# A change to a kernel

A Trainium2 kernel in Tile for eight cores. Each change is traced through the code before it is run; then its result is given, and at the end why.

## The inputs

From the reference program:

~~~python
kernel_name = 'mk_decoder_preln_d1_seqx_r4_9e4102'
~~~

The reference program's inputs, by name, type and shape, before any split over the cores:

~~~text
x: bfloat16 [4, 512, 512]
ctx_2048: bfloat16 [4, 512, 512]
L0_attn_W_qkv: bfloat16 [8192, 512]
L0_attn_W_z: bfloat16 [4096, 512]
L0_attn_W_b: bfloat16 [32, 512]
L0_attn_W_a: bfloat16 [32, 512]
L0_attn_conv_w: bfloat16 [8192, 1, 4]
L0_attn_dt_bias: bfloat16 [32]
L0_attn_A_log: bfloat16 [32]
L0_attn_norm_w: bfloat16 [128]
L0_attn_W_out: bfloat16 [512, 4096]
L0_ffn_w1: bfloat16 [2048, 512]
L0_ffn_w2: bfloat16 [512, 2048]
~~~

## The kernel

This version passes the check below. Parts that the changes do not touch are left out, as marked.

~~~python
import concourse.bass as bass
from concourse import mybir
F32 = mybir.dt.float32
BF = mybir.dt.bfloat16
F16 = mybir.dt.float16
I32 = mybir.dt.int32
ET = mybir.EngineType
AF = mybir.ActivationFunctionType
ALU = mybir.AluOpType
AX = mybir.AxisListType
PSUM = bass.MemoryType.PSUM
DRAM = bass.MemoryType.DRAM
GRP = [list(range(8))]
def input_shard_spec():
    bt = ("core_a", "core_b")
    al = ("core_a", "core_b", "hbm")
    return {
        "x": (bt, None, None),
        "ctx_2048": (bt, None, None),
        "L0_attn_W_z": ("hbm", None),
        "L0_attn_W_b": ("hbm", None),
        "L0_attn_W_a": ("hbm", None),
# ... lines 23 to 28 left out
DBG = None
def dump(nc, name, ap):
    if DBG is not None and name in DBG:
        nc.sync.dma_start(out=DBG[name][:], in_=ap)
def bc(ap, axis, n):
    u = ap.unsqueeze(axis)
    sh = list(u.shape)
    sh[axis] = n
    return u.broadcast_to(sh)
def kernel(tc, ins, outs):
# ... lines 39 to 44 left out
    V, A, P, G, S = nc.vector, nc.scalar, nc.tensor, nc.gpsimd, nc.sync
    from contextlib import ExitStack
    with ExitStack() as st:
        cst = st.enter_context(tc.tile_pool(name="cst", bufs=1))
        fx = st.enter_context(tc.tile_pool(name="fx", bufs=1))
        ov = st.enter_context(tc.tile_pool(name="ov", bufs=1))
        ps_pool = st.enter_context(tc.tile_pool(name="ps", bufs=8, space=PSUM))
        dr = st.enter_context(tc.tile_pool(name="dr", bufs=1, space=DRAM))
        def ps(shape, dt=F32):
            return ps_pool.tile(shape, dt, tag="ps", name="ps")
# ... lines 55 to 61 left out
        xt = ov.tile([128, 4, 512], BF, name="xt", offset=0)
        for i in range(4):
            S.dma_start(out=xt[:, i, :], in_=x[0, i * 128:(i + 1) * 128, :])
        wabT = ov.tile([128, 4, 32], BF, name="wabT", offset=7168)
        S.dma_start_transpose(out=wabT[:, :, 0:16], in_=ins["L0_attn_W_a"][:, :])
        S.dma_start_transpose(out=wabT[:, :, 16:32], in_=ins["L0_attn_W_b"][:, :])
        def wpiece(src):
            t = ov.tile([128, 4, 512], BF, name="wst", tag="wst", bufs=4, offset=7680)
            S.dma_start_transpose(out=t[:], in_=src)
            return t
# ... lines 72 to 76 left out
        def need(i):
            if i < 12 and i not in pieces:
                pieces[i] = wpiece(wsrc[i])
        vecs = cst.tile([1, 32], BF, name="vecs")
        S.dma_start(out=vecs[:, 0:16], in_=ins["L0_attn_dt_bias"][:].unsqueeze(0))
        S.dma_start(out=vecs[:, 16:32], in_=ins["L0_attn_A_log"][:].unsqueeze(0))
        cwn = ov.tile([32, 512], BF, name="cwn", offset=6144)
        cwf = cw[:, :, :].rearrange("(r c) o k -> r (c o k)", c=128)
        S.dma_start(out=cwn[0:8, :], in_=cwf[bass.ds(shalf * 8, 8), :])
        S.dma_start(out=cwn[8:16, :], in_=cwf[bass.ds(shalf * 8 + 16, 8), :])
        S.dma_start(out=cwn[16:32, :], in_=cwf[bass.ds(shalf * 16 + 32, 16), :])
        need(0)
        nwc = cst.tile([128, 1], BF, name="nwc")
        S.dma_start(out=nwc[:], in_=ins["L0_attn_norm_w"][:].unsqueeze(1))
        need(1)
        w1, w2 = ins["L0_ffn_w1"], ins["L0_ffn_w2"]
        w1n = ov.tile([128, 2, 512], BF, name="w1n", offset=83712)
        S.dma_start(out=w1n[:], in_=w1[:, :].rearrange("(a p) f -> p a f", p=128))
        w2n = ov.tile([64, 2048], BF, name="w2n", offset=85760)
        S.dma_start(out=w2n[:], in_=w2[:, :])
        need(2)
        need(3)
        WoT = fx.tile([128, 16, 512], BF, name="WoT")
        S.dma_start_transpose(out=WoT[:], in_=Wo[:, :])
        ident = cst.tile([128, 128], BF, name="ident")
        G.memset(ident[:], 0.0)
        G.affine_select(out=ident[:], in_=ident[:], compare_op=ALU.not_equal, fill=1.0, base=0,
                        pattern=[[-1, 128]], channel_multiplier=1)
        nhalf = cst.tile([128, 4], F32, name="nhalf")
        G.memset(nhalf[:], -0.5)
        istk = cst.tile([128, 64], BF, name="istk")
# ... lines 108 to 111 left out
        istk2 = cst.tile([128, 64], BF, name="istk2")
        G.tensor_scalar(istk2[:], istk[:], 2.0, None, op0=ALU.mult)
        u128 = cst.tile([128, 128], F32, name="u128")
# ... lines 115 to 117 left out
        onesf = cst.tile([128, 128], F32, name="onesf")
        G.memset(onesf[:], 1.0)
        strict = cst.tile([128, 128], BF, name="strict")
# ... lines 121 to 123 left out
        low = cst.tile([128, 128], BF, name="low")
# ... lines 125 to 127 left out
        sel = cst.tile([80, 16], BF, name="sel")
# ... lines 129 to 132 left out
        ones = cst.tile([128, 128], BF, name="ones")
        G.memset(ones[:], 1.0)
        small = st.enter_context(tc.tile_pool(name="small", bufs=4))
        def ln_stats(src_list, n):
            mv = small.tile([128, 4, 2], F32, name="mv")
            for i, s_ in enumerate(src_list):
                bs = small.tile([128, V.BN_STATS_DIM], F32, name="bs")
                V.bn_stats(bs[:], s_)
                V.bn_aggr(mv[:, i, :], bs[:])
            ve = small.tile([128, 4], F32, name="ve")
            V.tensor_scalar(ve[:, 0:n], mv[:, 0:n, 1], 1e-5, None, op0=ALU.add)
            rs = small.tile([128, 4], F32, name="rs")
            G.tensor_tensor(rs[:, 0:n], ve[:, 0:n], nhalf[:, 0:n], op=ALU.pow)
            return mv, rs
        def rsqrt_steps(dst, src, np_, n, pool, its):
            xh = pool.tile([128, n], F32, name="rqx", bufs=1)
            t = pool.tile([128, n], F32, name="rqt", bufs=1)
            V.tensor_scalar(dst.bitcast(I32), src.bitcast(I32), -0.5, 1597463007.0, op0=ALU.mult, op1=ALU.add)
            V.tensor_scalar(xh[0:np_, :], src, -0.5, None, op0=ALU.mult)
            for _ in range(its):
                V.tensor_tensor(t[0:np_, :], dst, dst, op=ALU.mult)
                V.tensor_tensor(t[0:np_, :], t[0:np_, :], xh[0:np_, :], op=ALU.mult)
                yield
                V.scalar_tensor_tensor(dst, t[0:np_, :], 1.5, dst, op0=ALU.add, op1=ALU.mult)
            yield
        hT = ov.tile([128, 4, 512], BF, name="hT", offset=24064)
        mv, rs = ln_stats([xt[:, i, :] for i in range(4)], 4)
        for i in range(4):
            xn = ov.tile([128, 512], BF, name="xn", tag="xn", bufs=2, offset=4096)
            V.tensor_scalar(xn[:], xt[:, i, :], mv[:, i, 0:1], rs[:, i:i + 1], op0=ALU.subtract, op1=ALU.mult)
            pt = ps([128, 4, 128], BF)
            for k in range(4):
                P.transpose(pt[:, k, :], xn[:, k * 128:(k + 1) * 128], ident[:])
            A.activation(hT[:, :, i * 128:(i + 1) * 128], pt[:], AF.Copy)
        pcw = ps([128, 4, 32], BF)
        for k in range(4):
            P.transpose(pcw[:, k, :], cwn[:, k::4], ident[0:32, 0:32])
        wcol = cst.tile([128, 4, 32], BF, name="wcol")
        V.tensor_copy(wcol[:], pcw[:])
        g = cst.tile([128, 64], F32, name="g")
        lnb = cst.tile([128, 64], F32, name="lnb")
        Gc = cst.tile([128, 2, 64], F32, name="Gc")
        ghl = cst.tile([80, 512], BF, name="ghl")
        G.memset(ghl[:], 0.0)
        eg = cst.tile([128, 64], F32, name="eg")
        egc = cst.tile([128, 64], F32, name="egc")
        gsl = cst.tile([128, 64], F32, name="gsl")
        ksl = cst.tile([128, 64], F32, name="ksl")
        kse = cst.tile([128, 64], F32, name="kse")
        Db = fx.tile([128, 4, 16, 128], BF, name="Db")
        dtm = ov.tile([128, 2, 4, 4, 128], F32, name="dtm", offset=98304)
        def gates():
# ... lines 185 to 191 left out
            vbc = cst.tile([128, 32], F32, name="vbc")
            V.tensor_copy(vbc[:, 0:16], pvec[:, 0:16])
            A.activation(vbc[:, 16:32], pvec[:, 16:32], AF.Exp)
            gx = ov.tile([128, 4, 32], F32, name="gx", offset=93952)
            V.tensor_tensor(gx[:, :, 0:16], pab[:, :, 0:16], bc(vbc[:, 0:16], 1, 4), op=ALU.add)
            V.tensor_scalar(gx[:, :, 16:32], pab[:, :, 16:32], -1.0, None, op0=ALU.mult)
            ga = ov.tile([128, 4, 32], F32, name="ga", offset=94464)
# ... lines 199 to 202 left out
            spl = ov.tile([128, 4, 32], F32, name="spl", offset=94976)
            V.scalar_tensor_tensor(spl[:], gx[:], 0.0, ga[:], op0=ALU.max, op1=ALU.add)
            V.scalar_tensor_tensor(g[:].rearrange("p (a h) -> p a h", a=4), spl[:, :, 0:16], -1.0,
                                   bc(vbc[:, 16:32], 1, 4), op0=ALU.mult, op1=ALU.mult)
# ... lines 207 to 216 left out
            gt32 = ov.tile([16, 512], F32, name="gt32", offset=78592)
            V.tensor_copy(gt32[:], pGT[:])
            V.tensor_copy(ghl[0:16, :], gt32[:])
            gr1 = ov.tile([16, 512], F32, name="gr1", offset=80640)
            V.tensor_tensor(gr1[:], gt32[:], ghl[0:16, :], op=ALU.subtract)
            gm16 = ov.tile([16, 512], BF, name="gm16", offset=82688)
# ... lines 223 to 230 left out
        def decay(tt):
            for q in range(4):
                pd = ps([128, 4, 128])
                P.matmul(pd[:], lhsT=ident[:], rhs=bc(low[:], 1, 4), start=True, stop=False)
                for hi in range(4):
                    h = q * 4 + hi
                    P.matmul(pd[:, hi, :], lhsT=sel[:, h:h + 1].broadcast_to([80, 128]),
                             rhs=ghl[:, tt * 128:tt * 128 + 128], start=False, stop=(hi == 3))
                c0 = tt * 16 + q * 4
                V.tensor_tensor(dtm[:, tt % 2, q, :, :], pd[:], bc(gsl[:, c0:c0 + 4], 2, 128), op=ALU.subtract)
                yield
        def decay_exps(pr_):
            for t_ in (2 * pr_, 2 * pr_ + 1):
                for hf in range(2):
                    A.activation(Db[:, t_, hf * 8:hf * 8 + 8, :].rearrange("p (a h) t -> p a h t", a=2),
                                 dtm[:, t_ % 2, 2 * hf:2 * hf + 2, :, :], AF.Exp)
        def gate_exps():
            A.activation(eg[:], Gc[:, 0, :], AF.Exp)
            A.activation(egc[:], Gc[:, 1, :], AF.Exp)
            A.activation(kse[:], ksl[:], AF.Exp)
        pay = ov.tile([128, 2048], BF, name="pay", offset=38912)
        pdr = dr.tile([128, 2048], BF, name="pdr")
        wdr = dr.tile([8, 128, 2048], BF, name="wdr")
        def quant(src, np_, n, sc, aoff, toff):
            sm = small.tile([128, 1], F32, name="qsm")
            V.tensor_reduce(sm[0:np_, :], src, axis=AX.X, op=ALU.add, apply_absolute_value=True)
            V.tensor_scalar(sc, sm[0:np_, :], 1.0 / n, 1e-5, op0=ALU.mult, op1=ALU.max)
            th = small.tile([128, 2], F32, name="qth")
            V.tensor_scalar(th[0:np_, 0:1], sc, 0.5, None, op0=ALU.mult)
            V.tensor_scalar(th[0:np_, 1:2], sc, -0.5, None, op0=ALU.mult)
            a = ov.tile([128, n], BF, name="qa%d" % aoff, offset=aoff)
            V.tensor_scalar(a[0:np_, :], src, th[0:np_, 1:2], None, op0=ALU.is_lt)
            t = ov.tile([128, n], BF, name="qt%d" % toff, offset=toff)
# ... lines 264 to 266 left out
        def wquant():
            for a_ in range(2):
                sc = small.tile([128, 1], F32, name="wsc")
                t = quant(w1n[:, a_, :], 128, 512, sc[:], 89856 + a_ * 2048, 90880 + a_ * 2048)
                yield
                yield
                pt = ps([128, 4, 128], BF)
                for k in range(4):
                    P.transpose(pt[:, k, :], t[:, k * 128:(k + 1) * 128], ident[:])
                A.activation(pay[:, 0:1024].rearrange("p (k c) -> p k c", k=4)[:, :, a_ * 128:(a_ + 1) * 128], pt[:], AF.Copy)
                yield
            sc2 = small.tile([128, 1], F32, name="wsc2")
# ... lines 279 to 282 left out
            for kg in range(4):
                pt = ps([128, 4, 64], BF)
                for kk in range(4):
                    k = kg * 4 + kk
                    P.transpose(pt[:, kk, :], t2[0:64, k * 128:(k + 1) * 128], ident[0:64, 0:64])
                A.activation(pay[:, 1024 + kg * 256:1024 + (kg + 1) * 256].rearrange("p (k c) -> p k c", k=4), pt[:], AF.Copy)
                yield
            S.dma_start(out=pdr[:], in_=pay[:])
            V.tensor_scalar(WoT[:].rearrange("p a b -> p (a b)"), WoT[:].rearrange("p a b -> p (a b)"), nwc[:], None,
                            op0=ALU.mult)
        kq = fx.tile([128, 8, 4, 256], BF, name="kq")
        vtok = fx.tile([128, 4, 16, 128], BF, name="vtok")
        def kk(j, tt):
            return kq[:, j, tt, 0:128]
        def qq(j, tt):
            return kq[:, j, tt, 128:256]
        kqp = [None, None]
        def pre_units(i, c, ct, res, dve_dg):
            w = pieces[i]
            pp = ps([128, 512])
            for k in range(4):
                P.matmul(pp[:], lhsT=w[:, k, c * 128:(c + 1) * 128], rhs=hT[:, k, :], start=(k == 0), stop=(k == 3))
            pre = ov.tile([128, 516], BF, name="pre", tag="pre", bufs=4, offset=28160)
            G.memset(pre[:, 0:4], 0.0)
            A.activation(pre[:, 4:516], pp[:], AF.Copy)
            dg = ov.tile([128, 4, 128], BF, name="dg", tag="dg", bufs=4, offset=34816)
            (V if dve_dg else G).tensor_tensor(dg[:], bc(ident[:], 1, 4), bc(wcol[:, :, ct], 2, 128), op=ALU.mult)
            res.append((pre, dg))
            yield
        def conv_qk(pre, dg, j, isk, sqs):
            pc = ps([128, 512])
            for k in range(4):
                P.matmul(pc[:], lhsT=dg[:, k, :], rhs=pre[:, k + 1:k + 513], start=(k == 0), stop=(k == 3))
            dst = kq[:, j, :, 0:128] if isk else kq[:, j, :, 128:256]
            A.activation(dst, pc[:].rearrange("p (a b) -> p a b", a=4), AF.Silu)
            sq = ov.tile([128, 4, 128], BF, name="sq", tag="sq", bufs=2, offset=32768)
            G.tensor_tensor(sq[:], dst, dst, op=ALU.mult)
            sqs.append((sq, j, isk))
            yield
        def norm_qk(sq, j, isk):
            sqf = sq[:].rearrange("p a b -> p (a b)")
            for tt in range(4):
                P.matmul(kqp[0 if isk else 1][:, tt, j:j + 1], lhsT=sqf[:, tt * 128:(tt + 1) * 128], rhs=ones[:, 0:1],
                         start=True, stop=True)
        def qk_stream(isk):
            res, sqs = [], []
            for n in range(8):
                i = (0 if isk else 2) + n // 4
                need(i)
                yield from pre_units(i, n % 4, n + (8 if isk else 0), res, isk)
                if n % 4 == 3:
                    need(i + 4)
# ... lines 335 to 343 left out
        def v_stream():
            res = []
            def conv(h):
                pre, dg = res[h]
                pc = ps([128, 4, 128])
                for tt in range(4):
                    for k in range(4):
                        s0 = tt * 128 + k + 1
                        P.matmul(pc[:, tt, :], lhsT=pre[:, s0:s0 + 128], rhs=dg[:, k, :],
                                 start=(k == 0), stop=(k == 3))
                A.activation(vtok[:, :, h, :], pc[:], AF.Silu)
                yield
            for h in range(16):
# ... lines 357 to 365 left out
        def z_stream():
            szh[0] = ov.tile([128, 16, 512], BF, name="sz", offset=98304)
            for h in range(16):
                i = 8 + h // 4
                need(i)
                w = pieces[i]
                c = h % 4
                pp = ps([128, 512])
                for k in range(4):
                    P.matmul(pp[:], lhsT=w[:, k, c * 128:(c + 1) * 128], rhs=hT[:, k, :], start=(k == 0), stop=(k == 3))
                A.activation(szh[0][:, h, :], pp[:], AF.Silu)
                yield
        n2 = cst.tile([128, 32], F32, name="n2")
        n1 = cst.tile([128, 32], F32, name="n1")
        ka = cst.tile([128, 32], F32, name="ka")
        ks = cst.tile([128, 64], F32, name="ks")
        skn = cst.tile([128, 64], F32, name="skn")
        q2e = cst.tile([128, 32], F32, name="q2e")
        def knorms():
            k2c = cst.tile([128, 32], F32, name="k2c")
            V.tensor_scalar(k2c[:], kqp[0][:].rearrange("p a b -> p (a b)"), 1e-24, None, op0=ALU.max)
            for _ in rsqrt_steps(n1[:], k2c[:], 128, 32, cst, 3):
                pass
            V.tensor_tensor(n2[:], n1[:], n1[:], op=ALU.mult)
            V.tensor_tensor(ka[:], k2c[:], n1[:], op=ALU.mult)
        def kscales():
            def v3(t):
                return t.rearrange("p (b e) -> p b e", e=2)
            V.scalar_tensor_tensor(v3(skn[:]), v3(eg[:]), -1.0, bc(n1[:], 2, 2), op0=ALU.mult, op1=ALU.mult)
            V.tensor_tensor(v3(ks[:]), v3(kse[:]), bc(n2[:], 2, 2), op=ALU.mult)
        That = [fx.tile([128, 16, 128], BF, name="That%d" % i) for i in range(4)]
        PB = [slice(0, 64), slice(64, 128)]
        def zero_that():
            for t_ in range(4):
                G.memset(That[t_][64:128, :, 0:64], 0.0)
        def kqpart(tt):
            for jg in range(2):
                KQ = ov.tile([128, 4, 128], BF, name="KM", tag="KM", bufs=4, offset=74496)
                pk = ps([128, 4, 128])
                for jj in range(4):
                    j = jg * 4 + jj
                    P.matmul(pk[:, jj, :], lhsT=kk(j, tt), rhs=qq(j, tt), start=True, stop=True)
                c0 = tt * 8 + jg * 4
                V.tensor_tensor(KQ[:], pk[:], bc(n2[:, c0:c0 + 4], 2, 128), op=ALU.mult)
                d_ = Db[:, tt, jg * 8:jg * 8 + 8, :].rearrange("p (j e) t -> p j e t", e=2)
                V.tensor_tensor(d_, bc(KQ[:], 2, 2), d_, op=ALU.mult)
                yield
        def newton(tt, hh):
            h0 = hh * 8
            KM = ov.tile([128, 4, 128], BF, name="KM", tag="KM", bufs=4, offset=74496)
            pk = ps([128, 4, 128])
            for jj in range(4):
                j = hh * 4 + jj
                P.matmul(pk[:, jj, :], lhsT=kk(j, tt), rhs=kk(j, tt), start=True, stop=True)
            for jj in range(4):
                j = hh * 4 + jj
                V.scalar_tensor_tensor(KM[:, jj, :], pk[:, jj, :], n2[:, tt * 8 + j:tt * 8 + j + 1],
                                       strict[:], op0=ALU.mult, op1=ALU.mult)
            Ao = ov.tile([128, 8, 64], BF, name="Ao", tag="Ao", bufs=3, offset=56064)
            U12 = ov.tile([128, 8, 64], BF, name="U12", tag="U12", bufs=6, offset=47872)
            for dst, rows, c0 in ((Ao, PB[0], 0), (Ao, PB[1], 64), (U12, PB[0], 64)):
                V.tensor_tensor(dst[rows, :, :].rearrange("p (j e) t -> p j e t", e=2), bc(KM[rows, :, c0:c0 + 64], 2, 2),
                                Db[rows, tt, h0:h0 + 8, c0:c0 + 64].rearrange("p (j e) t -> p j e t", e=2), op=ALU.mult)
            R = ov.tile([128, 8, 64], BF, name="R", tag="R", bufs=6, offset=59136)
            V.tensor_tensor(R[:], bc(istk[:], 1, 8), Ao[:], op=ALU.subtract)
            yield
            pt = ps([128, 8, 64])
            for hi in range(8):
                for a in PB:
                    P.matmul(pt[a, hi, :], lhsT=Ao[a, hi, :], rhs=istk[a, :], start=True, stop=True)
            At = ov.tile([128, 8, 64], BF, name="At", tag="At", bufs=5, offset=65280)
            V.tensor_tensor(At[:], pt[:], bc(istk[:], 1, 8), op=ALU.add)
            yield
            for it in range(5):
# ... lines 440 to 443 left out
                Z = ov.tile([128, 8, 64], BF, name="Z", tag="Z", bufs=4, offset=70400)
# ... lines 445 to 450 left out
                if it == 4:
# ... lines 452 to 454 left out
                    RT = ov.tile([128, 8, 64], BF, name="RT", tag="RT", bufs=2, offset=54016)
                    A.activation(RT[0:64, :, :], pT[0:64, :, :], AF.Copy)
                R = ov.tile([128, 8, 64], BF, name="R", tag="R", bufs=6, offset=59136)
                A.activation(R[:], pr[:], AF.Copy)
                yield
            ka_ = bc(ka[:, tt * 8 + hh * 4:tt * 8 + hh * 4 + 4], 2, 2)
            for rows, c0 in ((PB[0], 0), (PB[1], 64)):
                G.tensor_tensor(That[tt][rows, h0:h0 + 8, c0:c0 + 64].rearrange("p (j e) t -> p j e t", e=2),
# ... lines 463 to 478 left out
        def prep(tt):
            Ks = ov.tile([128, 16, 128], BF, name="Ks", tag="Ks", bufs=2, offset=78592)
            Kst[tt] = Ks
            for jg in range(2):
                pk = ps([128, 4, 128])
                for jj in range(4):
                    P.matmul(pk[:, jj, :], lhsT=kk(jg * 4 + jj, tt), rhs=ident[:], start=True, stop=True)
                c0 = tt * 16 + jg * 8
                V.tensor_tensor(Ks[:, jg * 8:jg * 8 + 8, :].rearrange("p (j e) c -> p j e c", e=2),
                                bc(pk[:], 2, 2),
                                bc(ks[:, c0:c0 + 8].rearrange("p (j e) -> p j e", e=2), 3, 128), op=ALU.mult)
                yield
        def step(gen):
            try:
                next(gen)
                return True
            except StopIteration:
                return False
        def seq(*gs):
            for g_ in gs:
                yield from g_
        with tc.manual_schedule(engines={ET.PE, ET.Activation, ET.DVE, ET.Pool}):
            kqp[0] = ps([128, 4, 8])
            ga_, kk_ = seq(gates(), decay(0), decay(1)), qk_stream(True)
            step(ga_)
            step(kk_)
            step(kk_)
            zero_that()
            while True:
                a_ = step(ga_)
                b_ = step(kk_)
                b_ = step(kk_) or b_
                if not (a_ or b_):
                    break
            gate_exps()
# ... lines 514 to 517 left out
            def fill_c():
                yield from qk_stream(False)
                V.tensor_scalar(q2e[:], kqp[1][:].rearrange("p a b -> p (a b)"), 1e-24, 1e-6, op0=ALU.max, op1=ALU.mult)
                yield from v_stream()
                yield from z_stream()
            def side():
# ... lines 524 to 527 left out
                for t_ in (0, 1, 2):
                    while newt_done[t_] < 2:
                        yield
                    yield from kqpart(t_)
                    if t_ < 2:
                        yield from prep(t_)
                while newt_done[3] < 2:
                    yield
                yield from kqpart(3)
# ... lines 537 to 545 left out
            rnd, nxt = 0, 0
            while nxt < 8 or chains:
                if nxt < 8 and rnd >= 2.7 * nxt:
                    chains.append((nxt // 2, newton(nxt // 2, nxt % 2)))
                    nxt += 1
                for ch in list(chains):
                    if not step(ch[1]):
                        chains.remove(ch)
                        newt_done[ch[0]] += 1
# ... lines 555 to 559 left out
                rnd += 1
            while True:
                a_ = step(fill)
                b_ = step(wq)
                c_ = step(sd)
                if not (a_ or b_ or c_):
                    break
        sz = szh[0]
        dump(nc, "Db", Db[:])
        with tc.collective(replica_groups=GRP, shared_outs=[wdr[:]], sems=1) as cc:
            inc = cc.remote_dma_broadcast_einops(wdr[:], pdr[:], remote_sem=cc.sems[0], repeat="R p f -> S R p f")
            cc.wait_inc(cc.sems[0], inc, acquire=[wdr[:]], expected_ns=16000)
        wE = ov.tile([128, 8, 2048], BF, name="wE", offset=0)
        St = [ov.tile([128, 4, 128], BF, name="St%d" % i, offset=38912 + i * 1024) for i in range(4)]
        Sd = [ov.tile([128, 4, 128], BF, name="Sd%d" % i, offset=43008 + i * 1024) for i in range(4)]
        xnA = fx.tile([128, 512], BF, name="xnA")
        xnB = fx.tile([128, 512], BF, name="xnB")
        xns = [xnA, xnB]
        x2s = [ov.tile([128, 512], F32, name="x2_0", offset=73472), ov.tile([128, 512], F32, name="x2_1", offset=36864)]
        evd = [dr.tile([8, 64, 512], BF, name="evd%d" % i) for i in range(2)]
        x1s, cxs, vTs = [None] * 2, [None] * 4, [None] * 4
        def e_units(c, q, Es):
            E = ov.tile([128, 4, 128], BF, name="E", tag="E", bufs=6, offset=90880)
            Eq = None
            if c > 0:
# ... lines 585 to 590 left out
                Eq = ov.tile([128, 4, 128], BF, name="Eq", tag="Eq", bufs=4, offset=86784)
# ... lines 592 to 595 left out
                for hi in range(4):
                    A.activation(Eq[:, hi, :], pk[:, hi, :], AF.Copy, scale=eg[:, c0 + hi:c0 + hi + 1])
            Es.append((E, Eq))
        def d_units(c, q, Es):
            E = Es[q][0]
            pq = ps([128, 4, 128])
            for hi in range(4):
                h = q * 4 + hi
                P.matmul(pq[:, hi, :], lhsT=That[c][:, h, :], rhs=vtok[:, c, h, :], start=True, stop=(c == 0))
                if c > 0:
                    P.matmul(pq[:, hi, :], lhsT=That[c][:, h, :], rhs=E[:, hi, :], start=False, stop=True)
            A.activation(E[:], pq[:], AF.Copy)
        def u_units(c, q, Es):
# ... lines 609 to 613 left out
            if c > 0:
                V.tensor_tensor(St[q][:], Sd[q][:], pS[:], op=ALU.add)
            else:
                V.tensor_copy(St[q][:], pS[:])
            if c < 2:
                col = (c + 1) * 16 + q * 4
                G.tensor_tensor(Sd[q][:], St[q][:], bc(egc[:, col:col + 4], 2, 128), op=ALU.mult)
        def o_units(c, q, Es):
            po = ps([128, 4, 128])
            for hi in range(4):
                h = q * 4 + hi
                P.matmul(po[:, hi, :], lhsT=Es[q][0][:, hi, :], rhs=Db[:, c, h, :], start=True, stop=(c == 0))
                if c > 0:
                    P.matmul(po[:, hi, :], lhsT=Es[q][1][:, hi, :], rhs=ident[:], start=False, stop=True)
            d = sz[:, q * 4:q * 4 + 4, c * 128:c * 128 + 128]
            V.tensor_tensor(d, po[:], d, op=ALU.mult)
        def finish_tt(tt):
            i, p_ = tt // 2, tt % 2
            own = slice(64 * p_, 64 * p_ + 64)
            oth = slice(64 - 64 * p_, 128 - 64 * p_)
            if p_ == 0:
                x1s[i] = ov.tile([128, 512], F32, name="x1", tag="x1", bufs=2, offset=69376)
            x1 = x1s[i]
            xo = ov.tile([128, 512], BF, name="xo", offset=94016 if tt == 3 else 77568)
            S.dma_start(out=xo[own, :], in_=x[0, bass.ds(shalf * 64 + 128 * tt, 64), :])
            us = vtok[:, tt, :, :]
            for q in range(4):
                A.activation(us[:, q * 4:q * 4 + 4, :], sz[:, q * 4:q * 4 + 4, tt * 128:tt * 128 + 128], AF.Square)
                if q % 2:
                    yield
            prs = ps([128, 16])
            for h in range(16):
                P.matmul(prs[:, h:h + 1], lhsT=us[:, h, :], rhs=ones[:, 0:1], start=True, stop=True)
            rr = small.tile([128, 16], F32, name="rr", bufs=1)
            V.scalar_tensor_tensor(rr[:].rearrange("p (j e) -> p j e", e=2), prs[:].rearrange("p (j e) -> p j e", e=2),
                                   1.0 / 128, bc(q2e[:, tt * 8:tt * 8 + 8], 2, 2), op0=ALU.mult, op1=ALU.add)
            rp = small.tile([128, 16], F32, name="rp", bufs=1)
            yield from rsqrt_steps(rp[:], rr[:], 128, 16, small, 2)
            rt = small.tile([128, 16], BF, name="rt", bufs=1)
            V.tensor_copy(rt[:], rp[:])
            yield
            prt = ps([16, 128], BF)
            P.transpose(prt[:], rt[:], ident[:])
            rb = small.tile([16, 128], BF, name="rb", bufs=1)
            A.activation(rb[:], prt[:], AF.Copy)
            yield
            for q in range(4):
                pb = ps([128, 4, 128])
                for hi in range(4):
                    h = q * 4 + hi
                    P.matmul(pb[:, hi, :], lhsT=ident[0:16, h:h + 1].broadcast_to([16, 128]), rhs=rb[:],
                             start=True, stop=True)
                for jc in range(2):
                    c0 = tt * 128 + jc * 64
                    yv = kq[:, 2 * q:2 * q + 2, tt, :].rearrange("p j (e t) -> p j e t", e=2)
                    V.tensor_tensor(yv[:, :, :, bass.ds(voff[jc ^ p_], 64)],
                                    pb[:, :, jc * 64:jc * 64 + 64].rearrange("p (j e) t -> p j e t", e=2),
                                    sz[:, q * 4:q * 4 + 4, c0:c0 + 64].rearrange("p (j e) t -> p j e t", e=2), op=ALU.mult)
                yield
            pO = ps([128, 512])
            for h in range(16):
                P.matmul(pO[:], lhsT=kq[:, h // 2, tt, (h % 2) * 128:(h % 2) * 128 + 128], rhs=WoT[:, h, :],
                         start=(h == 0), stop=(h == 15))
                if h % 4 == 3 and h < 15:
                    yield
            snd = ov.tile([128, 512], BF, name="snd", offset=75520)
            A.activation(snd[own, :], pO[oth, :], AF.Copy)
            V.tensor_tensor(x1[own, :], pO[own, :], xo[own, :], op=ALU.add)
            yield
            ev = vtok[own, 0:2, :, :].rearrange("p a b c -> p (a b c)").rearrange("p (r f) -> p r f", r=8)
            dst = evd[p_][:] if i == 0 else ev
            with tc.collective(replica_groups=GRP, shared_outs=[dst], sems=1) as cc:
                inc = cc.remote_dma_broadcast_einops(dst, snd[own, :], remote_sem=cc.sems[0], repeat="R p f -> S R p f" if i == 0 else "R p f -> S p R f")
                cc.wait_inc(cc.sems[0], inc, acquire=[dst], expected_ns=5500)
            if i == 0:
                evs = ov.tile([128, 512], BF, name="evs", offset=97024)
                S.dma_start(out=evs[own, :], in_=evd[p_][bass.ds(spart, 1), :, :].rearrange("a p f -> p (a f)"))
                recv[tt] = evs[own, :]
            else:
                recv[tt] = ev[:, bass.ds(vpart, 1), :].rearrange("p a f -> p (a f)")
            yield
        recv = [None] * 4
        tail = []
        gate = []
        half = []
        exps = [False] * 4
        def tail_const():
            G.memset(xnA[64:128, :], 0.0)
            G.memset(xnB[0:64, :], 0.0)
        def ctx_load(tt):
            i, p_ = tt // 2, tt % 2
            own = slice(64 * p_, 64 * p_ + 64)
            row = 64 - 64 * p_
            if i == 0:
                cx = fx.tile([128, 512], BF, name="cx%d" % p_)
                vT = fx.tile([128, 4, 66], BF, name="vT%d" % p_)
            else:
                cx = ov.tile([128, 512], BF, name="cy%d" % p_, offset=90880 + 1024 * p_)
                vT = ov.tile([128, 4, 66], BF, name="vU%d" % p_, offset=92928 + 544 * p_)
                xns.append(ov.tile([128, 512], BF, name="xnC%d" % p_, offset=86784 + 1024 * p_))
                G.memset(xns[tt][row:row + 64, :], 0.0)
            cxs[tt], vTs[tt] = cx, vT
            G.memset(cx[row:row + 64, :], 0.0)
            G.memset(cx[row:row + 1, :], 1.0)
            S.dma_start(out=cx[own, :], in_=ctx[0, bass.ds(shalf * 64 + 128 * tt, 64), :])
            if i == 0:
                yield
                yield
            pt = ps([128, 4, 64], BF)
            for k in range(4):
                P.transpose(pt[:, k, :], cx[own, k * 128:(k + 1) * 128], ident[own, own])
            G.memset(vT[:, :, 64:66], 1.0)
            V.tensor_copy(vT[:, :, 0:64], pt[:])
            yield
        def xattn(tt):
            i, p_ = tt // 2, tt % 2
            own = slice(64 * p_, 64 * p_ + 64)
            row = 64 - 64 * p_
            while recv[tt] is None or tt >= len(xns):
                yield
            xn_ = xns[tt]
            for _ in range(0 if tail else 6):
                yield
            x1 = x1s[i]
            cx, vT = cxs[tt], vTs[tt]
            V.tensor_tensor(x1[own, :], x1[own, :], recv[tt], op=ALU.add)
            bs = small.tile([128, V.BN_STATS_DIM], F32, name="bs")
            mv = small.tile([128, 2], F32, name="xmv")
            V.bn_stats(bs[own, :], x1[own, :])
            V.bn_aggr(mv[own, :], bs[own, :])
            ve = small.tile([128, 1], F32, name="xve")
            V.tensor_scalar(ve[own, :], mv[own, 1:2], 1e-5, None, op0=ALU.add)
            rs = small.tile([128, 1], F32, name="xrs")
            G.tensor_tensor(rs[own, :], ve[own, :], nhalf[own, 0:1], op=ALU.pow)
            yield
            V.tensor_scalar(xn_[own, :], x1[own, :], mv[own, 0:1], rs[own, :], op0=ALU.subtract, op1=ALU.mult)
            yield
            mx = small.tile([128, 4], F32, name="mx")
            for m in range(4):
                pS = ps([128, 512])
                P.matmul(pS[:], lhsT=xn_[own, m * 128:(m + 1) * 128], rhs=cx[own, :], start=True, stop=True)
                V.reduce_max(mx[:, m:m + 1], pS[:], axis=AX.X)
                if m % 2:
                    yield
            mxb = small.tile([128, 4], BF, name="mxb")
            V.tensor_scalar(mxb[:], mx[:], -1.0, None, op0=ALU.mult)
            yield
            pm = ps([128, 512], BF)
            for m in range(4):
                P.transpose(pm[row:row + 1, m * 128:(m + 1) * 128], mxb[:, m:m + 1], ident[:])
            A.activation(xn_[row:row + 1, :], pm[row:row + 1, :], AF.Copy)
            yield
            yield
            eT = ov.tile([128, 4, 512], BF, name="eT", tag="eT", bufs=2, offset=47872)
            for n in range(4):
                pS = ps([128, 512])
                P.matmul(pS[:], lhsT=cx[:, n * 128:(n + 1) * 128], rhs=xn_[:], start=True, stop=True)
                A.activation(eT[:, n, :], pS[:], AF.Exp, scale=0.125)
                if n % 2:
                    yield
            exps[tt] = True
            pr = ps([128, 4, 128])
            for m in range(4):
                for n in range(4):
                    P.matmul(pr[:, m, 0:65], lhsT=eT[:, n, m * 128:(m + 1) * 128], rhs=vT[:, n, 0:65],
                             start=(n == 0), stop=(n == 3))
            rc = small.tile([128, 4], F32, name="rc")
            V.reciprocal(rc[:], pr[:, :, 64])
            rT = ov.tile([128, 4, 64], BF, name="rT", offset=38912 if tt == 2 else 47104)
            V.tensor_tensor(rT[:], pr[:, :, 0:64], bc(rc[:], 2, 64), op=ALU.mult)
            yield
            yield
            px = ps([128, 512])
            for m in range(4):
                P.matmul(px[own, m * 128:(m + 1) * 128], lhsT=rT[:, m, :], rhs=ident[:], start=True, stop=True)
            V.tensor_tensor(x2s[i][own, :], x1[own, :], px[own, :], op=ALU.add)
            yield
        def ffn(i):
            x2 = x2s[i]
            mv, rs = ln_stats([x2[:]], 1)
            yield
            xn3 = ov.tile([128, 512], F32, name="xn3", offset=56064)
            V.tensor_scalar(xn3[:], x2[:], mv[:, 0, 0:1], rs[:, 0:1], op0=ALU.subtract, op1=ALU.mult)
            def aq(mx_):
                sc = small.tile([128, 3], F32, name="aqs")
                V.tensor_scalar(sc[:, 2:3], mx_, 1.0 / 127.0, 1e-5 / 127.0, op0=ALU.mult, op1=ALU.max)
                V.reciprocal(sc[:, 1:2], sc[:, 2:3])
                return sc
            am = small.tile([128, 1], F32, name="am")
            V.tensor_reduce(am[:], xn3[:], axis=AX.X, op=ALU.max, apply_absolute_value=True)
            sc = aq(am[:])
            xq = ov.tile([128, 512], F16, name="xq", offset=58112)
            V.tensor_scalar(xq[:], xn3[:], sc[:, 1:2], 1536.0, op0=ALU.mult, op1=ALU.add)
            xi = ov.tile([128, 512], BF, name="xi", offset=59136)
            V.tensor_scalar(xi[:], xq[:], -1536.0, 127.0, op0=ALU.add, op1=ALU.min)
            while i == 1 and not half:
                yield
            pt = ps([128, 4, 128], BF)
            for k in range(4):
                P.transpose(pt[:, k, :], xi[:, k * 128:(k + 1) * 128], ident[:])
            xiT = ov.tile([128, 4, 128], BF, name="xiT", offset=60160)[:] if i == 0 else kq[:].rearrange("p a b c -> p (a b c)")[:, 4096:4608].rearrange("p (a b) -> p a b", a=4)
            A.activation(xiT, pt[:], AF.Copy)
            yield
            yield
            if i == 0:
                yield from gate[0]()
            gl = ov.tile([128, 2048], BF, name="gl", offset=61184)[:] if i == 0 else kq[:].rearrange("p a b c -> p (a b c)")[:, 0:2048]
            gm = small.tile([128, 4], F32, name="gm")
            for n in range(4):
                ph = ps([128, 512])
                for k in range(4):
                    P.matmul(ph[:], lhsT=xiT[:, k, :], rhs=wE[:, 2 * n:2 * n + 2, k * 256:(k + 1) * 256],
                             start=(k == 0), stop=(k == 3))
                A.activation(gl[:, n * 512:(n + 1) * 512], ph[:],
                             AF.Gelu_apprx_tanh, scale=sc[:, 2:3])
                V.tensor_reduce(gm[:, n:n + 1], gl[:, n * 512:(n + 1) * 512], axis=AX.X, op=ALU.max,
                                apply_absolute_value=True)
                yield
                yield
            gmm = small.tile([128, 1], F32, name="gmm")
            V.reduce_max(gmm[:], gm[:], axis=AX.X)
            s2 = aq(gmm[:])
            giT = ov.tile([128, 16, 128], BF, name="giT", offset=32768)[:] if i == 0 else kq[:].rearrange("p a b c -> p (a b c)")[:, 2048:4096].rearrange("p (a b) -> p a b", a=16)
            for n in range(4):
                gq = ov.tile([128, 512], F16, name="gq", tag="gq", bufs=2, offset=65280)
                V.tensor_scalar(gq[:], gl[:, n * 512:(n + 1) * 512], s2[:, 1:2], 1536.0, op0=ALU.mult, op1=ALU.add)
                gi = ov.tile([128, 512], BF, name="gi", tag="gi", bufs=2, offset=67328)
                V.tensor_scalar(gi[:], gq[:], -1536.0, 127.0, op0=ALU.add, op1=ALU.min)
                yield
                pt = ps([128, 4, 128], BF)
                for k in range(4):
                    P.transpose(pt[:, k, :], gi[:, k * 128:(k + 1) * 128], ident[:])
                A.activation(giT[:, n * 4:n * 4 + 4, :], pt[:], AF.Copy)
            yield
            if i == 0:
                half.append(True)
            pf = ps([128, 512])
            for k in range(16):
                P.matmul(pf[:], lhsT=giT[:, k, :], rhs=wE[:, :, 1024 + k * 64:1024 + (k + 1) * 64],
                         start=(k == 0), stop=(k == 15))
                if k % 4 == 3 and k < 15:
                    yield
            ob = ov.tile([128, 512], BF, name="ob", offset=76544)
            V.scalar_tensor_tensor(ob[:], pf[:], s2[:, 2:3], x2[:], op0=ALU.mult, op1=ALU.add)
            yield
            dst = vtok[:, 2 * i:2 * i + 2, :, :].rearrange("p a b c -> p (a b c)").rearrange("p (r f) -> p r f", r=8)
            with tc.collective(replica_groups=GRP, shared_outs=[dst], sems=1) as cc:
                inc = cc.remote_dma_broadcast_einops(dst, ob[:], remote_sem=cc.sems[0], repeat="R p f -> S p R f")
                cc.wait_inc(cc.sems[0], inc, acquire=[dst], expected_ns=6000)
            for p_ in range(2):
                o = out[:, :, :].rearrange("b (t h p) f -> t b h p f", h=2, p=64)[2 * i + p_]
                for h_ in range(2):
                    S.dma_start(out=o[:, h_, :, :].rearrange("b p f -> p b f"), in_=dst[64 * p_:64 * p_ + 64, h_::2, :])
            yield
        queue = []
        def wait_units(n):
            for _ in range(n):
                yield
        def f(n=2):
            for _ in range(n):
                for g_ in list(queue):
                    if not step(g_):
                        queue.remove(g_)
        def emit_chunk(c):
            Es = []
            e_units(c, 0, Es)
            e_units(c, 1, Es)
            f(1)
            e_units(c, 2, Es)
            d_units(c, 0, Es)
            f(1)
            e_units(c, 3, Es)
            d_units(c, 1, Es)
            u_units(c, 0, Es)
            f(1)
            d_units(c, 2, Es)
            u_units(c, 1, Es)
            o_units(c, 0, Es)
            f(1)
            d_units(c, 3, Es)
            u_units(c, 2, Es)
            o_units(c, 1, Es)
            f(2)
            u_units(c, 3, Es)
            o_units(c, 2, Es)
            f(2)
            o_units(c, 3, Es)
            f(2)
        with tc.manual_schedule(engines={ET.PE, ET.Activation, ET.DVE, ET.Pool}):
            tail_const()
            S.dma_start(out=wE[:], in_=wdr[:].rearrange("s p f -> p s f"))
            for c in range(4):
                if c == 1:
                    queue.append(finish_tt(0))
                    queue.append(seq(ctx_load(0), ctx_load(1), prep(2)))
                if c == 2:
                    queue.append(prep(3))
                    queue.append(finish_tt(1))
                    x0_ = xattn(0)
                    queue.append(x0_)
                if c == 3:
                    fin2 = finish_tt(2)
                    queue.insert(0, fin2)
                    late = xattn(1)
                    queue.append(late)
                emit_chunk(c)
        tail.append(True)
        rest = [g_ for g_ in queue if g_ is not late and g_ is not fin2]
        def until_done(g_):
            while g_ in queue:
                yield
        def until_exp():
            while not exps[3]:
                yield
        gate.append(until_exp)
        fin3 = finish_tt(3)
        queue = [fin3, fin2] + rest + [seq(ctx_load(2), ctx_load(3)), late, seq(wait_units(6), xattn(2)),
                                       seq(xattn(3), ffn(1)), seq(until_done(late), *[until_done(g_) for g_ in rest], ffn(0))]
        while queue:
            for g_ in list(queue):
                for _ in range(3 if g_ is fin3 else 1):
                    if g_ in queue and not step(g_):
                        queue.remove(g_)
~~~

## The check

Each version is built for the chip and then run in the instruction-level simulator with its race detector on. The run must end, and the outputs must be finite and agree with the reference within bounds. A version can fail by a data race, a semaphore race, a deadlock, NaN or inf, wrong values, a read of memory that it has not written, or a refusal by the build. The simulator fills memory that was never written with NaN and refuses most reads of bytes that still belong to an earlier tile. Tile gives a tile its slot at its first write; tiles of one tag take their slots in the order in which the code first writes them, while other ready work may be reordered; a deadlock over slots is found when the kernel is built.

## Change 1, to the kernel above

~~~diff
--- before.py
+++ after.py
@@ -684,7 +684,7 @@
             dst = evd[p_][:] if i == 0 else ev
             with tc.collective(replica_groups=GRP, shared_outs=[dst], sems=1) as cc:
                 inc = cc.remote_dma_broadcast_einops(dst, snd[own, :], remote_sem=cc.sems[0], repeat="R p f -> S R p f" if i == 0 else "R p f -> S p R f")
-                cc.wait_inc(cc.sems[0], inc, acquire=[dst], expected_ns=5500)
+                cc.wait_inc(cc.sems[0], inc, acquire=[dst], expected_ns=8000)
             if i == 0:
                 evs = ov.tile([128, 512], BF, name="evs", offset=97024)
                 S.dma_start(out=evs[own, :], in_=evd[p_][bass.ds(spart, 1), :, :].rearrange("a p f -> p (a f)"))
@@ -696,6 +696,8 @@
         tail = []
         gate = []
         half = []
+        firsts = []
+        packed = []
         exps = [False] * 4
         def tail_const():
             G.memset(xnA[64:128, :], 0.0)
@@ -830,41 +832,55 @@
                                 apply_absolute_value=True)
                 yield
                 yield
+            (firsts if i else half).append(True)
+            while i == 1 and not packed:
+                yield
             gmm = small.tile([128, 1], F32, name="gmm")
             V.reduce_max(gmm[:], gm[:], axis=AX.X)
             s2 = aq(gmm[:])
             giT = ov.tile([128, 16, 128], BF, name="giT", offset=32768)[:] if i == 0 else kq[:].rearrange("p a b c -> p (a b c)")[:, 2048:4096].rearrange("p (a b) -> p a b", a=16)
+            gis = []
             for n in range(4):
                 gq = ov.tile([128, 512], F16, name="gq", tag="gq", bufs=2, offset=65280)
                 V.tensor_scalar(gq[:], gl[:, n * 512:(n + 1) * 512], s2[:, 1:2], 1536.0, op0=ALU.mult, op1=ALU.add)
-                gi = ov.tile([128, 512], BF, name="gi", tag="gi", bufs=2, offset=67328)
+                gi = ov.tile([128, 512], BF, name="gi", tag="gi", bufs=4, offset=39936)
                 V.tensor_scalar(gi[:], gq[:], -1536.0, 127.0, op0=ALU.add, op1=ALU.min)
-                yield
+                gis.append(gi)
+                if i == 0:
+                    yield
+            while i == 0 and not firsts:
+                yield
+            for n in range(4):
                 pt = ps([128, 4, 128], BF)
                 for k in range(4):
-                    P.transpose(pt[:, k, :], gi[:, k * 128:(k + 1) * 128], ident[:])
+                    P.transpose(pt[:, k, :], gis[n][:, k * 128:(k + 1) * 128], ident[:])
                 A.activation(giT[:, n * 4:n * 4 + 4, :], pt[:], AF.Copy)
-            yield
-            if i == 0:
-                half.append(True)
-            pf = ps([128, 512])
-            for k in range(16):
-                P.matmul(pf[:], lhsT=giT[:, k, :], rhs=wE[:, :, 1024 + k * 64:1024 + (k + 1) * 64],
-                         start=(k == 0), stop=(k == 15))
-                if k % 4 == 3 and k < 15:
+                if i == 0 or n % 2:
                     yield
+            yield
+            packed.append(True)
+            nh = 1 + i
+            w = 512 // nh
             ob = ov.tile([128, 512], BF, name="ob", offset=76544)
-            V.scalar_tensor_tensor(ob[:], pf[:], s2[:, 2:3], x2[:], op0=ALU.mult, op1=ALU.add)
-            yield
-            dst = vtok[:, 2 * i:2 * i + 2, :, :].rearrange("p a b c -> p (a b c)").rearrange("p (r f) -> p r f", r=8)
-            with tc.collective(replica_groups=GRP, shared_outs=[dst], sems=1) as cc:
-                inc = cc.remote_dma_broadcast_einops(dst, ob[:], remote_sem=cc.sems[0], repeat="R p f -> S p R f")
-                cc.wait_inc(cc.sems[0], inc, acquire=[dst], expected_ns=6000)
-            for p_ in range(2):
-                o = out[:, :, :].rearrange("b (t h p) f -> t b h p f", h=2, p=64)[2 * i + p_]
-                for h_ in range(2):
-                    S.dma_start(out=o[:, h_, :, :].rearrange("b p f -> p b f"), in_=dst[64 * p_:64 * p_ + 64, h_::2, :])
-            yield
+            for hh in range(nh):
+                cs = slice(hh * w, hh * w + w)
+                pf = ps([128, w])
+                for k in range(16):
+                    P.matmul(pf[:], lhsT=giT[:, k, :], rhs=wE[:, hh * (8 // nh):(hh + 1) * (8 // nh), 1024 + k * 64:1024 + (k + 1) * 64],
+                             start=(k == 0), stop=(k == 15))
+                    if k % 4 == 3 and k < 15 and i == 0:
+                        yield
+                V.scalar_tensor_tensor(ob[:, cs], pf[:], s2[:, 2:3], x2[:, cs], op0=ALU.mult, op1=ALU.add)
+                yield
+                dst = vtok[:, 2 * i + hh:2 * i + hh + 2 // nh, :, :].rearrange("p a b c -> p (a b c)").rearrange("p (r f) -> p r f", r=8)
+                with tc.collective(replica_groups=GRP, shared_outs=[dst], sems=1) as cc:
+                    inc = cc.remote_dma_broadcast_einops(dst, ob[:, cs], remote_sem=cc.sems[0], repeat="R p f -> S p R f")
+                    cc.wait_inc(cc.sems[0], inc, acquire=[dst], expected_ns=6000)
+                for p_ in range(2):
+                    o = out[:, :, :].rearrange("b (t h p) f -> t b h p f", h=2, p=64)[2 * i + p_]
+                    for h_ in range(2):
+                        S.dma_start(out=o[:, h_, :, cs].rearrange("b p f -> p b f"), in_=dst[64 * p_:64 * p_ + 64, h_::2, :])
+                yield
         queue = []
         def wait_units(n):
             for _ in range(n):
@@ -927,8 +943,9 @@
                 yield
         gate.append(until_exp)
         fin3 = finish_tt(3)
-        queue = [fin3, fin2] + rest + [seq(ctx_load(2), ctx_load(3)), late, seq(wait_units(6), xattn(2)),
-                                       seq(xattn(3), ffn(1)), seq(until_done(late), *[until_done(g_) for g_ in rest], ffn(0))]
+        x2g = seq(wait_units(6), xattn(2))
+        queue = [fin3, fin2] + rest + [seq(ctx_load(2), ctx_load(3)), late, x2g,
+                                       seq(xattn(3), until_done(x2g), ffn(1)), seq(until_done(late), *[until_done(g_) for g_ in rest], ffn(0))]
         while queue:
             for g_ in list(queue):
                 for _ in range(3 if g_ is fin3 else 1):
~~~

### Trace

1. Hunks in order.
 - `expected_ns=5500` becomes `8000` in `finish_tt`'s collective: a timing estimate only.
 - New Python lists `firsts` and `packed`.
 - `ffn`: `half` is filled earlier, after the four Gelu blocks. `firsts` and `packed` gate the two generators. Tag `gi` goes from 2 buffers at 67328 to 4 at 39936. The transposes move to a second loop over `gis`.
 - `ffn` tail: for i=1, `pf`, the `ob` columns, the collective and the stores are split into two halves of 256. Touched: tag `ps`, `ob`, `wE`, `vtok[:, 2]`, `vtok[:, 3]`, `out`, and one more collective with `sems=1`.
 - Queue: `x2g` is named, and `until_done(x2g)` stands before `ffn(1)`.

2. `expected_ns`: the increment waited for is still `inc`, on `cc.sems[0]`. The value can shift the order that the scheduler prefers, since the tail is outside `manual_schedule`. Data dependencies and the `acquire=[dst]` wait stay. This closes.

3. Do the Python gates end? `ffn(0)` passes `gate[0]()` once `exps[3]` is set by `xattn(3)`. It does its four Gelus, appends to `half`, writes four `gi` tiles, then loops on `while i == 0 and not firsts`. `ffn(1)` passes `while i == 1 and not half`, does its Gelus, appends to `firsts`, then loops on `not packed`. `ffn(0)` sees `firsts`, transposes and appends to `packed`. `ffn(1)` goes on. No ring: `half` and the `gi` writes of i=0 need nothing from `ffn(1)`. `until_done(x2g)` tests `g_ in queue`; `x2g` is itself a queue element and the driver removes it at StopIteration. `xattn(2)` waits for `recv[2]` and `xns`, given by `fin2` and `ctx_load(2)`, neither of which waits for an `ffn`. All loops end.

4. Does `ffn(1)` start with both halves of `x2s[1]` written? `xattn(3)` precedes it in its own `seq`, and `xattn(2)` is over by `until_done(x2g)`. The `x2[:]` read in `ln_stats` is therefore traced after both writes. This is firmer than before.

5. Space of `gi`: 512 BF is 1024 B, four are 39936..44032. Earlier owners are St[1..3] (39936..43008) and Sd[0] (43008..44032), last used within the emit chunks, all traced before the tail. `pay` (38912..43008) was read by the DMA to `pdr` earlier. Live neighbours: `giT` for i=0 is 32768..36864, `x2_1` is 36864..38912, and `rT` for tt=2 is 38912..39424. For tt=3, `rT` starts at 47104. None meets 39936..44032. Part of `e_units` and `u_units` is left out, but those run before the tail too. Closed.

6. Four `gi` slots for eight tiles: i=0 takes four and holds them until its transposes. i=1's first `gi` write is traced only after `packed`, which follows those transposes in code. Each can be released without any `gi` write of i=1. `gq` has two slots, and each is read by the very next DVE instruction. Does the wait for `firsts` starve anything? `ffn(1)` up to `firsts` needs `ps`, `xi`, `xn3` and `kq` ranges. `xi` of i=0 was read by its transposes in the same unit that wrote it, and that precedes `half`. If both wrote `xi` before either transposed there would be trouble, but `ffn(0)` has no yield between writing `xi` and transposing it, and `ffn(1)` is only started later than before. No cycle.

7. Small tags: `aqs` has four slots, and the tiles are sc and s2 for each i, four in all. `gm` and `gmm` need two each, of four. `gl`, `giT` and `xiT` for i=1 lie at `kq` elements 0..2048, 2048..4096 and 4096..4608, disjoint. `kq` was last read by `finish_tt`'s `pO` matmuls, which precede `recv[3]` and so `xattn(3)`.

8. `ob`, one slot: what order do the two generators give? Let round r be the one in which `ffn(0)` appends to `packed` and does k=0..3. `ffn(1)` stands before `ffn(0)` in the queue.
 - r+1: `ffn(1)` writes its `gi` tiles, transposes n=0,1. `ffn(0)` does k=4..7.
 - r+2: n=2,3. `ffn(0)` k=8..11.
 - r+3: `ffn(1)` takes the bare yield. `ffn(0)` k=12..15 and writes `ob`.
 - r+4: `ffn(1)` runs hh=0's sixteen matmuls and writes its new `ob`, then `ffn(0)` traces the collective that reads the old `ob`.
 
 So the second `ob`'s first write is traced before the first `ob`'s last read. Is this a slot deadlock? The slot is given at the first write and after the earlier tile's release, which depends on every accessor, the collective included. The write waits for that collective. The collective needs `ob` of i=0, already written, and `vtok[:, 0:2]`; neither depends on the second `ob`. This code is outside `manual_schedule`, so the waiting DVE instruction does not pin queue order, and ready work may pass. The collective of i=1 is traced at r+5, after that of i=0, so no collective is put ahead. No later `ps` tile is needed by i=0. It closes, provided that `tc.collective` does not wait for all work traced before it; nothing printed shows such a barrier.

9. `vtok` as destination. i=0 writes `vtok[:, 0:2]`, where `recv[2]` and `recv[3]` lie. Both are read in `xattn(2)` and `xattn(3)`, which end before `ffn(1)` can append to `firsts`; the i=0 collective comes after that. Other cores' writes are covered by `shared_outs=[dst]`, declared on each collective. i=1: hh=0 gives slice 2:3, hh=1 gives 3:4. The `us` reads of tt=2 and 3 in `finish_tt` precede `recv`. No overlap between halves.

10. Shapes of the halves, i=1: nh=2, w=256. rhs `wE[:, 0:4, 1024+k*64:...]` is 4×64 = 256 columns, then 4:8. Column index s*64+c equals the output column, so half 0 is columns 0..255 and half 1 is 256..511, as `cs`. `pf` is 1024 B, one slot and one bank, and k=0 has `start`, k=15 has `stop`. The group has a bank to itself, so the clear of the bank's written bits, as the Trainium skill describes in its PSUM page, harms no other group. `dst` is 16·128 = 2048 elements, as 8×256, matching `ob[:, cs]` per rank. `o[:, h_, :, cs]` is 4×64×256 and `dst[64*p_:..., h_::2, :]` is 64×4×256; the `rearrange` swaps b and p. For i=0, nh=1: 0:8, 512 and 0:2 are the old values.

11. Second half of `ob`: DVE writes columns 256..511 while the first collective may read 0..255. Disjoint bytes, same tile. The stores to `out` are disjoint in `cs`. Each half has its own collective context and waits on its own `inc`.

12. Operands: `scalar_tensor_tensor` reads `pf` from PSUM, `x2[:, cs]` and the [128,1] `s2` from SBUF. That is one PSUM tensor input, output BF in SBUF. Transposes of `gis[n]` write BF into BF `ps` tiles at even runs. Legal.

13. Weighing. No certain fault was met. The riskiest new access is the second `ob` write, traced ahead of the first `ob`'s collective read. It is closed by the release rule and by the tail being outside `manual_schedule`. Next is the extra collective, whose semaphore supply is not shown. The forecast is a pass.

Verdict before the run: it passes the check (chance of passing: 75 in 100).

### Result

The version passed the check.

## Why change 1 passed

A near version deadlocked:

~~~text
concourse.bass_interp.DeadlockException: Deadlock detected!
Tile gi_5064 (needed by I-5065, InstTensorScalarPtr from kernel.py::844) is waiting for a slot of tag 'gi' (without tag= or offset=, a tile's tag is its name) of pool 'ov' (bufs=4); all of that tag's slots are held by gi_5008, gi_5018, gi_5022, gi_5034.
Tile gq_5070 (needed by I-5071, InstTensorScalarPtr from kernel.py::842) is waiting for a slot of tag 'gq' (without tag= or offset=, a tile's tag is its name) of pool 'ov' (bufs=2); all of that tag's slots are held by gq_5062, gq_5066.
If the tiles on a line above must be live at the same time, raise bufs= for their tag or give some of them another tag.
[cut]
~~~

From that version to this one:

~~~diff
--- before.py
+++ after.py
@@ -698,4 +698,5 @@
         half = []
         firsts = []
+        packed = []
         exps = [False] * 4
         def tail_const():
@@ -833,4 +834,6 @@
                 yield
             (firsts if i else half).append(True)
+            while i == 1 and not packed:
+                yield
             gmm = small.tile([128, 1], F32, name="gmm")
             V.reduce_max(gmm[:], gm[:], axis=AX.X)
@@ -856,4 +859,5 @@
                     yield
             yield
+            packed.append(True)
             nh = 1 + i
             w = 512 // nh
~~~

The change could most easily have broken at tag `gi`: `bufs=4` must serve eight tiles. `ffn(0)` fills four, then yields while `firsts` is empty, so its transposes are traced later. `ffn(1)` appends to `firsts` and, without the gate, runs on with no yield for i=1: it writes its own `gi` tiles and traces `pt` tiles of tag `ps` before `ffn(0)` traces its transposes.

The near version's message shows this. gi_5064 waits while gi_5008, gi_5018, gi_5022 and gi_5034, by code order the four of `ffn(0)`, hold every slot. gq_5062 and gq_5066 are held behind it. The closing link is cut from the message. Likely it is tag `ps`: `ffn(1)`'s `pt` comes first in code order but needs the blocked `gi`, while `ffn(0)`'s `pt`, whose transposes would free `gi`, must come after it.

`while i == 1 and not packed: yield`, with `packed.append(True)` placed after `ffn(0)`'s transposes, puts all four releases ahead in the code. The deciding rule, that tiles of one tag are first written in code order, is the stated Tile rule; the message confirms the full slots.

On a chip. No chip run of this version is shown, and a pass in the simulator leaves that open.

The trace in hindsight. The forecast was right. Step 6 decided it: `ffn(1)`'s first `gi` write is traced only after `packed`, hence after the transposes that read the four held tiles. It did not spell out the second tag, `ps`, that likely closes the near version's cycle.



Step 8's rounds recount correctly, r to r+4. Its proviso that `tc.collective` does not wait for all earlier traced work was a guess; the default `wait_inc` executes nothing and holds no engine, and the pass shows the `ob` order builds. The pass also settles step 13's doubt about semaphore supply. Step 5 touched left-out lines of `e_units` and `u_units`, but rested on their place before the tail.

To carry over. When interleaved generators share a tag and one holds all its slots across a yield, check that the holder's last reads, and the PSUM tiles they write, are traced before the other generator's first write to that tag, or that they depend on neither that write nor work behind it.
